# A change to a kernel

A Trainium2 kernel in raw Bass. Each change is traced through the code before it is run; then its result is given, and at the end why.

## The inputs

The reference program's inputs, by name, type and shape:

~~~text
x: float32 [3125, 64]
src: int32 [100000]
dst: int32 [100000]
edge_attr_32: float32 [100000, 32]
edge_attr_64: float32 [100000, 64]
L0_gnn_W1: float32 [5, 64, 128]
L0_gnn_b1: float32 [5, 128]
L0_gnn_W2: float32 [5, 128, 64]
L0_gnn_b2: float32 [5, 64]
L0_gnn_We1: float32 [5, 32, 64]
L0_gnn_be1: float32 [5, 64]
L0_gnn_We2: float32 [5, 64, 64]
L0_gnn_be2: float32 [5, 64]
L0_gnn_res_w: float32 [5]
L0_gnn_dot_scale: float32 [5]
L0_gnn_ln_g: float32 [5, 64]
L0_gnn_ln_b: float32 [5, 64]
L1_gnn_weight: float32 [64, 64]
L1_gnn_bias: float32 [64]
L2_gnn_l1_wq: float32 [64, 128]
L2_gnn_l1_bq: float32 [128]
L2_gnn_l1_wk: float32 [64, 128]
L2_gnn_l1_bk: float32 [128]
L2_gnn_l1_wv: float32 [64, 128]
L2_gnn_l1_bv: float32 [128]
L2_gnn_l1_ws: float32 [64, 64]
L2_gnn_l1_bs: float32 [64]
L2_gnn_l2_wq: float32 [64, 128]
L2_gnn_l2_bq: float32 [128]
L2_gnn_l2_wk: float32 [64, 128]
L2_gnn_l2_bk: float32 [128]
L2_gnn_l2_wv: float32 [64, 128]
L2_gnn_l2_bv: float32 [128]
L2_gnn_l2_ws: float32 [64, 64]
L2_gnn_l2_bs: float32 [64]
~~~

## The kernel

This version passes the check below. Parts that the changes do not touch are left out, as marked.

~~~python
from contextlib import ExitStack
import concourse.bass as bass
from concourse import mybir
ALU = mybir.AluOpType
ACT = mybir.ActivationFunctionType
F32 = mybir.dt.float32
BF16 = mybir.dt.bfloat16
I32 = mybir.dt.int32
U32 = mybir.dt.uint32
U16 = mybir.dt.uint16
U8 = mybir.dt.uint8
F8 = mybir.dt.float8e4
AX_X = mybir.AxisListType.X
P = 128
N = 3125
D = 64
E = 100000
DA = 32
LAYERS = 5
HEADS = 2
W = -(-N // P)
NP = W * P
TAIL = N - (W - 1) * P
EP = 125
ET = E // EP
GT = 8
QUAD = 4
VP = -(-W // 2)
W2 = 2 * VP
TILES = -(-((E + VP * W * (P - 1)) // P + VP * (QUAD - 1)) // 32) * 32
NG = TILES // GT
U = 4
TRIPS = NG // U
IDS = D + LAYERS * D
ROW = IDS + 2
ROWS = E + P
LN_EPS = 1e-5
FAR = -1e30
HC = HEADS * D
TINY = 2.0 ** -60
FULL = 65535.0
STEEP = 1e28
JB = 4
IB = ET // JB
CC = 20
NCHUNK = IB // CC
CS = 8
SR = 4
QT = IB // CS
QN = JB * QT
PL = -(-LAYERS // 2)
KEEPS = 5
W7 = -(-W // JB)
CH = 4
CHUNKS = [(a, min(a + CH, W)) for a in range(0, W, CH)]
NCH = len(CHUNKS)
KEYS = [(a, min(a + P, ET)) for a in range(0, ET, P)]
G_LAG, S_LAG = 1, 5
RING = 4
PAIRS = NG + 8
CUTS = 4
CW = NP // CUTS
NQ = TILES // QUAD
RAW = 3
KEEP = 5
MADE = GT - KEEP
TURNS = -(-W // 4)
CTS = 4
ROWSUMS = 11
SC = [(a, min(a + 512, NP)) for a in range(0, NP, 512)]
SLOTS = HEADS * len(SC)
class Chain:
    def __init__(self, eng, sem, base=0):
        self.eng, self.sem, self.base, self.n = eng, sem, base, 0
    def __call__(self, ins):
        self.n += 1
        ins.then_inc(self.sem, 1)
        self.eng.wait_ge(self.sem, self.base + self.n)
def graph_kernel(nc, x_in, src_in, dst_in, a32_in, a64_in, w1_in, b1_in, w2_in, b2_in, we1_in, be1_in,
                 we2_in, be2_in, resw_in, dots_in, lng_in, lnb_in, gw_in, gb_in, conv_in, out):
    with ExitStack() as ctx:
        def sb(name, shape, dt=F32):
            return ctx.enter_context(nc.sbuf_tensor(name, shape, dt))
        def sem(name):
            return ctx.enter_context(nc.semaphore(name))
        def dram(name, shape, dt=F32):
            return nc.dram_tensor(name, shape, dt, kind="Internal").ap()
# ... lines 88 to 116 left out
        BIG = 46976
        big = sb("big", [P, BIG])
        ps = ctx.enter_context(nc.psum_tensor("ps", [P, 4096], F32))
        def carver(at=0):
            at = [at]
            def carve(*shape, dt=F32):
                n = 1
                for s in shape:
                    n *= s
                words = -(-n * {F32: 4, I32: 4, U32: 4, BF16: 2, U16: 2, U8: 1}[dt] // 4)
                v = big[:, at[0]:at[0] + words]
                at[0] += words
                assert at[0] <= BIG, (at[0], BIG)
                if dt != F32:
                    v = v.bitcast(dt)
                if len(shape) == 2:
                    v = v.rearrange("p (a b) -> p a b", a=shape[0])
                if len(shape) == 3:
                    v = v.rearrange("p (a b c) -> p a b c", a=shape[0], b=shape[1])
                return v
            carve.at = at
            return carve
        carve = carver()
# ... lines 140 to 144 left out
        after = carver(b_base)
# ... lines 146 to 161 left out
        carve = carver(shared)
# ... lines 163 to 213 left out
        carve = carver(b_base)
# ... lines 215 to 229 left out
        carve = carver()
# ... lines 231 to 236 left out
        tab = carve(W, D)
        tres = carve(W, D)
        tabq = carve(W2, 3 * D, dt=BF16)
        tabp = [tabq[:, 0:W, c * D:(c + 1) * D] for c in range(3)]
        slices = carve(RING, 2, 6 * D, dt=BF16)
        ohsR = carve(RING, 2 * GT * P, dt=U8)
        edge = carve(RING, GT, D)
        hbn = carve(2, 512)
        hidn = carve(2, 512)
        msg = carve(2, 512)
        res = carve(2, 512)
        parts = carve(RING, 3, 512, dt=BF16)
        hot = carve(RING, GT * P, dt=BF16)
        assert carve.at[0] <= BIG - TILES // 2
        carve = carver(c_base)
        hsrc = carve(W, D)
        craw = [carve(NP, dt=U16) for _ in range(RAW)]
        over_full = [carve(NP) for _ in range(2)]
        cfull = [carve(NP) for _ in range(2)]
        lnc = [carve(NP) for _ in range(2)]
        ct = carve(CTS, 512)
        assert carve.at[0] <= BIG - TILES // 2
        carve = carver(c_base)
# ... lines 260 to 276 left out
        def bank(b, n=1):
            return ps[:, b * 512:(b + n) * 512]
        pacc = bank(0, 4)
# ... lines 280 to 348 left out
        tab_res = sem("tab_res")
        tab_mid = sem("tab_mid")
        tab_lo = sem("tab_lo")
        l_chain = sem("l_chain")
        ohs_loaded = [sem(f"ohs_loaded{r}") for r in range(RING // 2)]
        sliced = sem("sliced")
        edge_loaded = [sem(f"edge_loaded{r}") for r in range(RING)]
        edge_pooled = [sem(f"edge_pooled{r}") for r in range(RING)]
        gathered = sem("gathered")
        m_ready = sem("m_ready")
        hi_ready = sem("hi_ready")
        res_ready = sem("res_ready")
        mid_ready = sem("mid_ready")
        lo_ready = sem("lo_ready")
        hot_made = sem("hot_made")
        hot_loaded = [sem(f"hot_loaded{r}") for r in range(RING // 2)]
        craw_loaded = [sem(f"craw_loaded{r}") for r in range(RAW)]
        over_made = sem("over_made")
        cfull_made = sem("cfull_made")
        ln_made = sem("ln_made")
        mask_done = sem("mask_done")
        mask_stored = [sem(f"mask_stored{r}") for r in range(2)]
# ... lines 371 to 377 left out
        scattered = sem("scattered")
# ... lines 379 to 404 left out
        PHASES = ["sorted", "unpacked", "L0", "L1", "conv0", "conv1"]
        def barrier(eng, name):
            eng.drain().then_inc(ended, 1)
            eng.wait_ge(ended, 5 * (PHASES.index(name) + 1))
        PE, DVE, SP = mybir.EngineType.PE, mybir.EngineType.DVE, mybir.EngineType.SP
        POOL, SCALAR = mybir.EngineType.Pool, mybir.EngineType.Activation
        SP_SHARE, POOL_SHARE, ACT_SHARE = (0, 3), (3, 6), (6, 8)
        SOFT = 16 * (POOL_SHARE[1] - POOL_SHARE[0])
        HARD = 16 * GT - SOFT
        CLAMPED = "the table was clamped when it was made on the chip"
        def hold(eng):
            eng.nop(nofuse=True)
        def nodes(t):
            return t.rearrange("(w p) f -> p w f", p=P)
        def flat(t):
            return t.rearrange("p w f -> p (w f)")
        def row_of(v, w):
            return v.rearrange("(o f) -> o f", o=1).to_broadcast([P, w])
        def over(v, n):
            return v.unsqueeze(2).to_broadcast([v.shape[0], v.shape[1], n])
        def each(v, n):
            return v.unsqueeze(1).to_broadcast([v.shape[0], n, v.shape[1]])
        conv = [conv_in[0:8], conv_in[8:16]]
        WEIGHT_DMAS = 8
        EDGE_DMAS = 4 + 2 * LAYERS + 1
        CONV_DMAS = 8
        class Step:
            def __init__(self, t, r):
                self.t, self.r = t, r
            def lag(self, k):
                return Step(self.t + (self.r - k) // U, (self.r - k) % U)
            @property
            def known(self):
                return isinstance(self.t, int)
            @property
            def i(self):
                return self.t * U + self.r
            def live(self, k=0):
                g = self.lag(k)
                return not g.known or 0 <= g.i < NG
        def steps(eng, body):
            for i in range(2 * U):
                body(Step(i // U, i % U))
            with eng.Fori(2, TRIPS) as t:
                for r in range(U):
                    body(Step(t, r))
            for i in range(NG, NG + S_LAG):
                body(Step(i // U, i % U))
        def past(i, k):
            return not isinstance(i, int) or i >= k
        def chunk(t, j, k):
            return t + (j + k) // JB, (j + k) % JB
        def starts(engine, t, lo, hi):
            n = (hi - lo) * U
            _, v = nc.values_load_multi_w_load_instructions(
                offs[0:1, bass.ds(t * n + lo * NG, n)], engines=(engine,), min_val=0, max_val=E, skip_runtime_bounds_check_because=CLAMPED)
            return v
        def load_edges(eng, v, s, lo, hi, col, landed):
            for j in range(lo, hi):
                eng.dma_start(edge[:, s.r, j, :], rows[bass.ds(v[s.r * (hi - lo) + j - lo], P), col]).then_inc(landed[s.r], 16)
        def load_ids(eng, v, r, lo, hi, landed):
            for j in range(lo, hi):
                eng.dma_start(rowst[:, r, j, :], rows[bass.ds(v[r * (hi - lo) + j - lo], P), IDS:ROW]).then_inc(landed[r], 16)
        def halves(v, top):
            return [y.with_bounds(min_val=0, max_val=top) for x in v for y in (x & 0xFFFF, x >> 16)]
        def blocks(engine, at):
            _, v = nc.values_load_multi_w_load_instructions(
                pairs[0:1, :, :].rearrange("o a b -> o (a b)")[0:1, bass.ds(at * (GT // 2), GT)], engines=(engine,),
                min_val=0, max_val=((W - 1) * D << 16) + (W - 1) * D, skip_runtime_bounds_check_because=CLAMPED)
            w = halves(v, (W - 1) * D)
            return w[:GT], w[GT:]
        def tables_of(engine, t):
            _, v = nc.values_load_multi_w_load_instructions(
                vtab[0:1, bass.ds(t * (2 * U), 2 * U)], engines=(engine,), min_val=0, max_val=(VP - 1) * 6 * D,
                skip_runtime_bounds_check_because=CLAMPED)
            return v
        def bucket_of(engine, at):
            _, v = nc.values_load_multi_w_load_instructions(
                bucket[0:1, bass.ds(at * (GT // 2), GT)], engines=(engine,), min_val=0,
                max_val=((W * W - 1) << 16) + W * W - 1, skip_runtime_bounds_check_because=CLAMPED)
            return halves(v, W * W - 1)
        @block.sync
        def _(sp):
# ... lines 488 to 491 left out
            def load_stage(t, j):
                tiles = bass.ds(j * IB + t * CS, CS)
                sp.dma_start(stage[0:EP, j, :, 0:D], a64_v[:, tiles, :]).then_inc(stage_loaded[j], 16)
                sp.dma_start(attr[0:EP, j, :, :], a32_v[:, tiles, :]).then_inc(stage_loaded[j], 16)
# ... lines 496 to 517 left out
            def load_keys(t, j):
                r = j % 2
                own = bass.ds(j * QT + t, 1)
                sp.dma_start(keyb[0:EP, r, :], keyT_v[own, :].to_broadcast([EP, CS * EP])).then_inc(key_loaded[r], 16)
                sp.dma_start(blkb[:, r, :], blkT_v[own, :].to_broadcast([P, CS * EP])).then_inc(key_loaded[r], 16)
            load_keys(0, 0)
            load_keys(0, 1)
            def feed(t, j):
                i = t * JB + j
                if not past(i, QN - 2):
                    sp.wait_ge(ranked, i + 1)
                    hold(sp)
                    load_keys(*chunk(t, j, 2))
                if past(i, 1) and not past(i, QN - 3):
                    sp.wait_ge(rows_sent[(j - 1) % JB], (t + (j - 1) // JB) * (16 * CS) + 16 * CS)
                    hold(sp)
                    load_stage(*chunk(t, j, 3))
            def feed_more(t, j):
                i = t * JB + j
                sp.wait_ge(ranked, i + 1)
                hold(sp)
                load_keys(*chunk(t, j, 2))
                sp.wait_ge(rows_sent[(j - 1) % JB], (t + (j - 1) // JB) * (16 * CS) + 16 * CS)
                hold(sp)
                load_stage(*chunk(t, j, 3))
# ... lines 543 to 553 left out
            def store_unpacked(t, r):
                i = t * U + r
                sp.wait_ge(ohs_kept, i * 4 + 4)
                hold(sp)
                sp.dma_start(ohsD[bass.ds(i, 1)].rearrange("o p f -> (o p) f"), ohsT[:, r % 2, :]).then_inc(unpacked_stored[r % 2], 16)
                sp.wait_ge(hots_ready, i * 2 + 2)
                sp.wait_ge(ohd_made, i + 1)
                hold(sp)
                sp.dma_start(ohdD[bass.ds(i, 1)].rearrange("o p f -> (o p) f"),
                             ohD[:, r % 2, 0:KEEP, :].rearrange("p a b -> p (a b)")).then_inc(dst_stored[r % 2], 16)
# ... lines 564 to 588 left out
            def load_group(s):
                sp.dma_start(ohsR[:, s.r:s.r + 2, :], ohsD[bass.ds(s.i, 2)].rearrange("g p f -> p g f")).then_inc(ohs_loaded[s.r // 2], 16)
            def load_hot(s, base):
                if not s.known or s.i >= RING:
                    sp.wait_ge(scattered, base + s.lag(RING).i + 2)
                    hold(sp)
                sp.dma_start(hot[:, s.r:s.r + 2, 0:KEEP * P], ohdD[bass.ds(s.i, 2)].rearrange("g p f -> p g f")).then_inc(hot_loaded[s.r // 2], 16)
# ... lines 596 to 622 left out
                def layer(v):
                    v = v[bass.ds(l, 1)]
                    return v.rearrange("o a b -> (o a) b") if len(v.shape) == 3 else v
# ... lines 626 to 668 left out
        def _(pool):
# ... lines 670 to 715 left out
            def half_hots(t, r):
                i = t * U + r
                pool.wait_ge(ids_masked, i + 1)
                if past(i, 2):
                    pool.wait_ge(half_done, i * 2 - 2)
                    pool.wait_ge(dst_stored[r % 2], t * 32 + 16 * (r // 2))
                hold(pool)
                for m in range(QUAD, GT):
                    last = pool.tensor_scalar(ohD[:, r % 2, m, :], iota1b[:, 0:P], idm[:, r % 2, GT + m:GT + m + 1], None, ALU.is_equal)
                last.then_inc(ohd_made, 1)
            def more_ids(t, r, v):
                pool.wait_ge(ids_masked, t * U + (r + 1))
                hold(pool)
                load_ids(pool, v, r, *POOL_SHARE, row_pooled)
# ... lines 730 to 749 left out
            def edges(base, col):
                def one(s, v):
                    if not s.known or s.i >= RING:
                        pool.wait_ge(m_ready, base + s.lag(RING).i + 1)
                        hold(pool)
                    load_edges(pool, v, s, *POOL_SHARE, col, edge_pooled)
# ... lines 756 to 771 left out
        def _(act):
            for k, (a, b) in enumerate(KEYS):
                act.wait_ge(key_turned, 2 * k + 1)
                act.copy(keyS[0:b - a, k, :], pC[0:b - a, 0:EP]).then_inc(key_kept, 1)
                act.wait_ge(key_turned, 2 * k + 2)
                act.copy(blkS[0:b - a, k, 0:EP], pD[0:b - a, 0:EP]).then_inc(key_kept, 1)
            for s in range(NCHUNK):
                act.wait_ge(counted, s + 1)
                act.copy(cnt[:, s * CC:(s + 1) * CC, :], pAB[s % 2][:, 0:CC * W].rearrange("p (c w) -> p c w", c=CC)).then_inc(count_kept, 1)
            act.wait_ge(edge_weights, 16 * EDGE_DMAS)
            ups = ps[:, 0:2048].rearrange("p (b f) -> p b f", b=4)
            def bias(t, j, p):
                at = (t * JB + j) * 3 + p
                n = P if p < 2 else D
                act.wait_ge(e_up, at + 1)
                if past(at, 2):
                    act.wait_ge(e_act, at - 1)
                act.activation(hb[0:n, (j + p) % 2, :, :], ups[0:n, :, 0:2 * EP], ACT.Identity, bias=be1[0:n, p:p + 1]).then_inc(e_biased, 1)
            def keep_edges(t, j, m):
                act.wait_ge(e_down, (t * JB + j) * KEEPS + m + 1)
                got = bank(4 + m % 2)[0:EP, :]
                if m < 4:
                    to = stage[0:EP, j, 4 * (m % 2):4 * (m % 2) + 4, D + (m // 2) * P:D + (m // 2 + 1) * P]
                    act.copy(to, got.rearrange("p (a f) -> p a f", a=4)).then_inc(e_kept, 1)
                else:
                    act.copy(stage[0:EP, j, :, D + 2 * P:IDS], got.rearrange("p (a f) -> p a f", a=CS)).then_inc(e_kept, 1)
            def stage_ids(t, j):
                tiles = bass.ds(j * IB + t * CS, CS)
                act.wait_ge(slot_ready, t * JB + (j + 1))
                act.copy(sidx[0:EP, j, :], slotf[0:EP, tiles])
                act.copy(stage[0:EP, j, :, IDS:ROW], ids[0:EP, tiles, :]).then_inc(stage_ready, 1)
            def fill(t, j):
                i = t * JB + j
                act.wait_ge(attr_turned, i + 1)
                if past(i, 2):
                    act.wait_ge(e_up, i * 3 - 3)
                act.copy(attT[:, j % 2, :], bank(7)[:, 0:2 * EP]).then_inc(attr_kept, 1)
                bias(t, j, 0)
                if past(i, 1):
# ... lines 811 to 828 left out
            def keep(t, r):
# ... lines 830 to 839 left out
                if r == U - 1:
                    act.wait_ge(ohs_kept, i * 4 + 4)
                    act.copy(dq.rearrange("p q k -> p (q k)")[:, bass.ds(t * (4 * U), 4 * U)], dqr).then_inc(dq_kept, 1)
                    act.wait_ge(dq_kept, t + 1)
            def more_ids(t, r, v):
                act.wait_ge(ids_masked, t * U + (r + 1))
                hold(act)
                load_ids(act, v, r, *ACT_SHARE, row_loaded)
# ... lines 848 to 867 left out
            barrier(act, "unpacked")
            def root(nth):
                act.wait_ge(var_ready, nth)
                act.activation(st[:, 4, :], st[:, 3, :], ACT.Sqrt).then_inc(root_ready, 1)
            def copy_turned(first):
                for k, (a, b) in enumerate(CHUNKS):
                    act.wait_ge(n_turned, first + (k + 1))
                    act.copy(xT[:, a * P:b * P], pT[k % 2][0:D, 0:(b - a) * P]).then_inc(n_copied, 1)
            def table_parts(nth, all_ready):
                act.wait_ge(tab_ready, all_ready)
                act.copy(tabp[0], tab).then_inc(tab_hi, 1)
                act.wait_ge(tab_res, nth + 1)
                act.copy(tabp[1], tres).then_inc(tab_mid, 1)
            def upper(s, base, positive):
                if s.lag(2).live():
                    g = s.lag(2)
                    act.wait_ge(m_ready, base + g.i + 1)
                    if not g.known or g.i >= RING:
                        act.wait_ge(scattered, base + g.lag(RING).i + 1)
                    if positive:
                        act.activation(parts[:, g.r, 0, :], msg[:, g.r % 2, :], ACT.Relu).then_inc(hi_ready, 1)
                    else:
                        act.copy(parts[:, g.r, 0, :], msg[:, g.r % 2, :]).then_inc(hi_ready, 1)
            def middle(s, base):
                if s.live(3):
                    g = s.lag(3)
                    act.wait_ge(res_ready, base + g.i + 1)
                    act.copy(parts[:, g.r, 1, :], res[:, g.r % 2, :]).then_inc(mid_ready, 1)
            def edge_pass(base, positive, col):
                v = list(starts(SCALAR, 0, *ACT_SHARE))
                for r in range(U):
                    load_edges(act, v, Step(0, r), *ACT_SHARE, col, edge_loaded)
                def body(s):
                    if s.r == 0 and (not s.known or RING <= s.i < NG):
                        hold(act)
                        v[:] = starts(SCALAR, s.t, *ACT_SHARE)
                    upper(s, base, positive)
                    if not s.known or RING <= s.i < NG:
                        hold(act)
                        load_edges(act, v, s, *ACT_SHARE, col, edge_loaded)
                    middle(s, base)
                steps(act, body)
            with act.Fori(0, LAYERS) as l:
                copy_turned(l * NCH)
                act.wait_ge(weights, l * (16 * WEIGHT_DMAS) + 16 * WEIGHT_DMAS)
                for k, (a, b) in enumerate(CHUNKS):
                    act.wait_ge(n_up, l * NCH + (k + 1))
                    if k >= 2:
                        act.wait_ge(n_act, l * NCH + (k - 1))
                    n = (b - a) * P
                    act.activation(hbn[:, k % 2, 0:n], pacc[:, (k % 2) * 512:(k % 2) * 512 + n], ACT.Identity, bias=cols[:, 0:1]).then_inc(n_biased, 1)
                table_parts(l, l * NCH + NCH)
                act.wait_ge(w_free, l + 1)
# ... lines 921 to 926 left out
            def find_over(w, c):
                act.wait_ge(craw_loaded[w % RAW], 16 * (w // RAW + 1))
                if w >= 2:
                    act.wait_ge(cfull_made, (w - 2) * CUTS + c + 1)
                span = slice(c * CW, (c + 1) * CW)
                act.activation(over_full[w % 2][:, span], craw[w % RAW][:, span], ACT.Relu, bias=step2[:, 2:3]).then_inc(over_made, 1)
            def log_counts(w, c):
                act.wait_ge(cfull_made, w * CUTS + c + 1)
                if c == 0 and w >= 2:
                    act.wait_ge(mask_stored[w % 2], 16 * (w // 2))
                span = slice(c * CW, (c + 1) * CW)
                act.activation(lnc[w % 2][:, span], cfull[w % 2][:, span], ACT.Ln, scale=2.0, bias=tiny[:, 0:1]).then_inc(ln_made, 1)
            def keep_counts(w, k):
                tau = w * TURNS + k
                if k % 2 == 0:
                    n = min(4, W - 4 * k) * P
                    act.wait_ge(ct_turned, tau + 1)
                    if tau >= CTS:
                        act.wait_ge(ct_used, tau - CTS + 1)
                    act.copy(ct[:, tau % CTS, 0:n], bank(tau % 4)[:, 0:n]).then_inc(ct_kept_a, 1)
            for k in range(2 * CUTS):
                find_over(k // CUTS, k % CUTS)
# ... lines 949 to 960 left out
            for n in range(2):
# ... lines 962 to 969 left out
                def exps(w, h):
                    at = n * W + w
                    act.wait_ge(bias_ready, at + 1)
                    act.activation(sm[:, w % 2, h, :], sm[:, w % 2, h, :], ACT.Exp, bias=nbias[:, w % 2, h:h + 1],
                                   accum_out=den[:, w % 2, h:h + 1]).then_inc(exp_made, 1)
                def keep_turned(w, slot):
                    tau = (n * W + w) * SLOTS + slot
                    if tau % 2:
                        b = slot % len(SC)
                        cols_n = min(4, W - 4 * b) * P
                        act.wait_ge(p_turned, tau + 1)
                        if tau >= 4:
                            act.wait_ge(pt_used, tau - 3)
                        act.copy(pt[:, tau % 4, 0:cols_n], bank(4 + tau % 2)[:, 0:cols_n]).then_inc(p_kept_a, 1)
                for w in range(W + 1):
                    for slot in range(SLOTS):
# ... lines 986 to 996 left out
        def _(pe):
# ... lines 998 to 1021 left out
            def turn_attr(t, j):
                i = t * JB + j
                pe.wait_ge(stage_loaded[j], t * 32 + 32)
                if past(i, 1):
                    pe.wait_ge(attr_kept, i)
                own = attr[0:EP, j, :, :].rearrange("p c f -> p (c f)")
                for k in range(2):
                    last = pe.transpose(bank(7)[:, k * EP:(k + 1) * EP], own[:, k * P:(k + 1) * P], ident[0:EP, 0:EP])
                last.then_inc(attr_turned, 1)
            def look_up(t, j):
                i = t * JB + j
                pe.wait_ge(lhot_made, i + 1)
                if past(i, 1):
                    pe.wait_ge(slot_ready, i)
                for c in range(CS):
                    last = pe.matmul(bank(6)[:, c * 2 * W:(c + 1) * 2 * W], lhot[:, j % 2, c * EP:c * EP + P],
                                     tabh.rearrange("p i k w -> p (i k w)")[:, bass.ds(t * (CS * 2 * W) + c * 2 * W, 2 * W)], start=True, stop=True)
                last.then_inc(looked, 1)
            def edge_up(t, j, p):
                at = (t * JB + j) * 3 + p
                n = P if p < 2 else D
                if past(at, 1):
                    pe.wait_ge(e_biased, at)
                for c in range(4):
                    last = pe.matmul(bank(c)[0:n, 0:2 * EP], we1[c * DA:(c + 1) * DA, p, 0:n], attT[c * DA:(c + 1) * DA, j % 2, :],
                                     start=True, stop=True)
                last.then_inc(e_up, 1)
# ... lines 1049 to 1066 left out
            def sort_step(t, j):
                turn_attr(t, j)
                look_up(t, j)
                i = t * JB + j
                pe.wait_ge(attr_kept, i + 1)
                edge_up(t, j, 0)
                if past(i, 1):
                    edge_down(*chunk(t, j, -1), 2)
                edge_up(t, j, 1)
                edge_down(t, j, 0)
                edge_up(t, j, 2)
                edge_down(t, j, 1)
# ... lines 1079 to 1117 left out
            def turn(src, first):
                for k, (a, b) in enumerate(CHUNKS):
                    if k >= 2:
                        pe.wait_ge(n_copied, first + (k - 1))
                    hold(pe)
                    for w in range(a, b):
                        last = pe.transpose(pT[k % 2][0:D, (w - a) * P:(w - a + 1) * P], src[:, w, :], ident[:, :])
                    last.then_inc(n_turned, 1)
            def open_sums():
                for b in range(4):
                    pe.matmul(bank(b), zerob[:, :], zerob[:, 0:1].to_broadcast([P, 512]), start=True, stop=False, skip_group_check=True)
            def gather_ready(g, base, nth):
                pe.wait_ge(ohs_loaded[g.r // 2], (nth * TRIPS + g.t) * 16 + 16)
                pe.wait_ge(sliced, base + g.i + 1)
                if not g.known or g.i >= RING:
                    pe.wait_ge(m_ready, base + g.lag(RING).i + 1)
                hold(pe)
            def gather(g, j):
                q = j // QUAD
                for k in range(2):
                    at = ((q * 2 + k) * QUAD + j % QUAD) * P
                    for c in range(3):
                        last = pe.matmul(pG[g.r][:, j * D:(j + 1) * D], ohsR[:, g.r, at:at + P].bitcast(F8),
                                         slices[:, g.r, q, (3 * k + c) * D:(3 * k + c + 1) * D],
                                         start=(k + c == 0), stop=(k + c == 3))
                return last
            def scatter_ready(g, base, nth):
                pe.wait_ge(lo_ready, base + g.i + 1)
                pe.wait_ge(hot_made, base + g.i + 1)
                pe.wait_ge(hot_loaded[g.r // 2], (nth * TRIPS + g.t) * 16 + 16)
            def scatter(g, j, w):
                for c in range(3):
                    last = pe.matmul(pacc[:, bass.ds(w[j], D)], hot[:, g.r, j * P:(j + 1) * P], parts[:, g.r, c, j * D:(j + 1) * D],
                                     start=False, stop=False, skip_group_check=True)
                return last
            def turn_over(s, w, base, nth):
                to, of = s.lag(S_LAG), s.lag(G_LAG)
                if s.live(S_LAG):
                    scatter_ready(to, base, nth)
                if s.live(G_LAG):
                    gather_ready(of, base, nth)
                for j in range(GT):
                    if s.live(G_LAG):
                        got = gather(of, j)
                    if s.live(S_LAG):
                        put = scatter(to, j, w)
                if s.live(G_LAG):
                    got.then_inc(gathered, 1)
                if s.live(S_LAG):
                    put.then_inc(scattered, 1)
            with pe.Fori(0, LAYERS) as l:
                pe.wait_ge(x_ready, l + 1)
                turn(x, l * NCH)
                pe.wait_ge(weights, l * (16 * WEIGHT_DMAS) + 16 * WEIGHT_DMAS)
                def node_up(k):
                    a, b = CHUNKS[k]
                    pe.wait_ge(n_copied, l * NCH + (k + 1))
                    if k >= 2:
                        pe.wait_ge(n_biased, l * NCH + (k - 1))
                    pe.matmul(pacc[:, (k % 2) * 512:(k % 2) * 512 + (b - a) * P], w1[:, :], xT[:, a * P:b * P], start=True, stop=True).then_inc(n_up, 1)
                node_up(0)
                for k, (a, b) in enumerate(CHUNKS):
# ... lines 1180 to 1187 left out
                open_sums()
                pe.wait_ge(tab_lo, l + 1)
                hold(pe)
                two = []
                def body(s):
                    if s.r % 2 == 0:
                        two[:] = blocks(PE, s.i)
                    turn_over(s, two[s.r % 2], l * NG, l)
                steps(pe, body)
                pe.drain().then_inc(summed, 1)
            barrier(pe, "L0")
            def plain_pass(base, nth):
                two = []
                def body(s):
                    if s.r % 2 == 0:
                        two[:] = blocks(PE, s.i)
                    turn_over(s, two[s.r % 2], base, nth)
                steps(pe, body)
                pe.drain().then_inc(summed, 1)
# ... lines 1207 to 1216 left out
            EVEN, ODD = (TURNS + 1) // 2, TURNS // 2
            def kept(tau):
                w, k = tau // TURNS, tau % TURNS
                if k % 2:
                    pe.wait_ge(ct_kept_v, w * ODD + k // 2 + 1)
                else:
                    pe.wait_ge(ct_kept_a, w * EVEN + k // 2 + 1)
            def turn_counts(w, k):
                tau = w * TURNS + k
                if k == 0:
                    pe.wait_ge(cfull_made, (w + 1) * CUTS)
                if tau >= 4:
                    kept(tau - 4)
                for a, v in enumerate(range(4 * k, min(4 * k + 4, W))):
                    last = pe.transpose(bank(tau % 4)[:, a * P:(a + 1) * P], cfull[w % 2][:, v * P:(v + 1) * P], ident[:, :])
                last.then_inc(ct_turned, 1)
            def sum_rows(w, k):
                tau = w * TURNS + k
                kept(tau)
                if k == 0 and w >= 2:
                    pe.wait_ge(row_taken, w - 1)
                for a, v in enumerate(range(4 * k, min(4 * k + 4, W))):
                    last = pe.matmul(bank(4 + w % 2)[:, 0:D], ct[:, tau % CTS, a * P:(a + 1) * P], hsrc[:, v, :], start=(v == 0), stop=(v == W - 1))
                last.then_inc(ct_used, 1)
                if k == TURNS - 1:
                    pe.nop(nofuse=True)
                    pe.drain().then_inc(row_summed, 1)
            pe.wait_ge(tab_ready, (LAYERS + 1) * NCH)
            AHEAD = 2
# ... lines 1246 to 1265 left out
                def scores(w, c, h):
                    sigma = (n * W + w) * SLOTS + 2 * c + h
                    a, b = SC[c]
                    if sigma >= 4:
                        pe.wait_ge(s_taken, sigma - 3)
                    pe.matmul(bank(sigma % 4)[:, 0:b - a], qT[h * D:(h + 1) * D, w * P:(w + 1) * P], kT[h * D:(h + 1) * D, a:b],
                              start=True, stop=True).then_inc(s_made, 1)
                def turn_p(w, slot):
                    tau = (n * W + w) * SLOTS + slot
                    h, b = slot // len(SC), slot % len(SC)
                    pe.wait_ge(exp_made, (n * W + w) * 2 + h + 1)
                    if tau >= 2:
                        pe.wait_ge((p_kept_v, p_kept_a)[tau % 2], tau // 2)
                    for i, v in enumerate(range(4 * b, min(4 * b + 4, W))):
                        last = pe.transpose(bank(4 + tau % 2)[:, i * P:(i + 1) * P], sm[:, w % 2, h, v * P:(v + 1) * P], ident[:, :])
                    last.then_inc(p_turned, 1)
# ... lines 1282 to 1306 left out
            open_sums()
            pe.wait_ge(tab_lo, LAYERS + 1)
            plain_pass(LAYERS * NG, LAYERS)
        @block.vector
        def _(dve):
# ... lines 1312 to 1393 left out
            def leaky(t, j, p):
                i = t * JB + j
                at = i * 3 + p
                n = P if p < 2 else D
                dve.wait_ge(e_biased, at + 1)
                if past(at, 2):
                    dve.wait_ge(e_down, i * KEEPS + (-1, 0, 2)[p])
                k = (j + p) % 2
                dve.scalar_tensor_tensor(hid[0:n, k, :, :], hb[0:n, k, :, :], 0.1, hb[0:n, k, :, :], ALU.mult, ALU.max).then_inc(e_act, 1)
# ... lines 1403 to 1480 left out
            def two_in_one(to, of, shift):
                of = of.rearrange("o (a b) -> o a b", b=2)
                chain(dve.tensor_scalar(to, of[:, :, 0], shift, None, ALU.logical_shift_left))
                chain(dve.tensor_scalar(of[:, :, 1], of[:, :, 1], shift + 16, None, ALU.logical_shift_left))
                chain(dve.tensor_tensor(to, to, of[:, :, 1], ALU.bitwise_or))
# ... lines 1486 to 1507 left out
            def count_tiles(t, r):
# ... lines 1509 to 1512 left out
                for m in range(GT):
# ... lines 1514 to 1516 left out
                    if past(i, 1) or m:
                        dve.wait_ge(c_added[(m - 1) % GT], i + (1 if m else 0))
                    dve.tensor_tensor(own, own, bank(4 + m // 2)[:, m % 2 * 2 * P:(m % 2 + 1) * 2 * P], ALU.add).then_inc(c_added[m], 1)
                    if not past(i, NG - 1) or not isinstance(i, int):
# ... lines 1521 to 1551 left out
            chain(dve.tensor_copy(x0, x))
            def norm(ch, to, affine, nth):
                ch(dve.tensor_reduce(st[:, 0, :], t1, AX_X, ALU.add))
                ch(dve.tensor_scalar(st[:, 1, :], st[:, 0, :], 1.0 / D, None, ALU.mult))
# ... lines 1556 to 1558 left out
                dve.tensor_scalar(st[:, 3, :], st[:, 2, :], 1.0 / D, LN_EPS, ALU.mult, ALU.add).then_inc(var_ready, 1)
                dve.wait_ge(root_ready, nth)
                ch(dve.reciprocal(st[:, 5, :], st[:, 4, :]))
                ch(dve.tensor_tensor(to, t1, over(st[:, 5, :], D), ALU.mult))
# ... lines 1563 to 1565 left out
            sums = pacc[:, 0:W * D]
            def table_parts(nth):
                dve.wait_ge(tab_hi, nth + 1)
                dve.tensor_tensor(tres, tab, tabp[0], ALU.subtract).then_inc(tab_res, 1)
                dve.wait_ge(tab_mid, nth + 1)
                dve.tensor_tensor(tabp[2], tres, tabp[1], ALU.subtract).then_inc(tab_lo, 1)
                dve.wait_ge(tab_lo, nth + 1)
            def remake(s, base):
                if s.live(2):
                    g = s.lag(2)
                    if not g.known or g.i >= RING:
                        dve.wait_ge(scattered, base + g.lag(RING).i + 1)
                        hold(dve)
                    dve.tensor_tensor(hot[:, g.r, KEEP * P:].rearrange("p (a b) -> p a b", a=MADE), each(iota1b[:, 0:P], MADE),
                                      over(dstl[:, bass.ds(g.i * GT + KEEP, MADE)], P), ALU.is_equal).then_inc(hot_made, 1)
            names = []
            def slice_tables(s, base):
                if s.live(0):
                    if s.r == 0:
                        hold(dve)
                        names[:] = tables_of(DVE, s.t)
                    if not s.known or s.i >= RING:
                        dve.wait_ge(gathered, base + s.lag(RING).i + 1)
                        hold(dve)
                    for q in range(2):
                        last = dve.tensor_copy(slices[:, s.r, q, :], flat(tabq)[:, bass.ds(names[s.r * 2 + q], 6 * D)])
                    last.then_inc(sliced, 1)
            def message(s, base, kind, nth):
                if s.live(2):
                    g = s.lag(2)
                    dve.wait_ge(gathered, base + g.i + 1)
                    if not g.known or g.i >= 2:
                        dve.wait_ge(res_ready, base + g.lag(2).i + 1)
                    got = pG[g.r][:, :]
                    if kind == "edge":
                        dve.wait_ge(edge_loaded[g.r], (nth * TRIPS + g.t) * HARD + HARD)
                        dve.wait_ge(edge_pooled[g.r], (nth * TRIPS + g.t) * SOFT + SOFT)
                        dve.tensor_tensor(msg[:, g.r % 2, :], got, edge[:, g.r, :, :].rearrange("p c f -> p (c f)"), ALU.mult).then_inc(m_ready, 1)
                    else:
                        dve.wait_ge(edge_loaded[g.r], (nth * TRIPS + g.t) * HARD + HARD)
                        dve.wait_ge(edge_pooled[g.r], (nth * TRIPS + g.t) * SOFT + SOFT)
                        dve.tensor_tensor(msg[:, g.r % 2, :], got, edge[:, g.r, :, :].rearrange("p c f -> p (c f)"), ALU.add).then_inc(m_ready, 1)
            def rest(s, base, kind):
                if s.live(3):
                    g = s.lag(3)
                    dve.wait_ge(hi_ready, base + g.i + 1)
                    if not g.known or g.i >= 2:
                        dve.wait_ge(lo_ready, base + g.lag(2).i + 1)
                    if kind == "relu":
                        dve.scalar_tensor_tensor(res[:, g.r % 2, :], msg[:, g.r % 2, :], 0.0, parts[:, g.r, 0, :], ALU.max, ALU.subtract).then_inc(res_ready, 1)
                    else:
                        dve.tensor_tensor(res[:, g.r % 2, :], msg[:, g.r % 2, :], parts[:, g.r, 0, :], ALU.subtract).then_inc(res_ready, 1)
            def lower(s, base):
                if s.live(4):
                    g = s.lag(4)
                    dve.wait_ge(mid_ready, base + g.i + 1)
                    dve.tensor_tensor(parts[:, g.r, 2, :], res[:, g.r % 2, :], parts[:, g.r, 1, :], ALU.subtract).then_inc(lo_ready, 1)
            chain(dve.memset(tabq[:, W:, :], 0.0))
            dve.drain().then_inc(x_ready, 1)
            dve.drain().then_inc(w_free, 1)
            END = 11
            with dve.Fori(0, LAYERS) as l:
                dve.wait_ge(weights, l * (16 * WEIGHT_DMAS) + 16 * WEIGHT_DMAS)
                def node_act(k):
                    n = (CHUNKS[k][1] - CHUNKS[k][0]) * P
                    dve.wait_ge(n_biased, l * NCH + (k + 1))
                    if k >= 2:
                        dve.wait_ge(n_down, l * NCH + (k - 1))
                    dve.scalar_tensor_tensor(hidn[:, k % 2, 0:n], hbn[:, k % 2, 0:n], 0.1, hbn[:, k % 2, 0:n], ALU.mult, ALU.max).then_inc(n_act, 1)
                node_act(0)
                for k, (a, b) in enumerate(CHUNKS):
                    if k + 1 < NCH:
                        node_act(k + 1)
                    dve.wait_ge(n_down, l * NCH + (k + 1))
                    dve.tensor_tensor(tab[:, a:b, :], pAB[k % 2][:, 0:(b - a) * D].rearrange("p (w f) -> p w f", w=b - a),
                                      each(rowb[:, 0, :], b - a), ALU.add).then_inc(tab_ready, 1)
                table_parts(l)
                def body(s):
                    slice_tables(s, l * NG)
                    message(s, l * NG, "edge", l)
                    rest(s, l * NG, "edge")
                    lower(s, l * NG)
                    remake(s, l * NG)
                steps(dve, body)
                lc = Chain(dve, l_chain, l * END)
                lc(dve.tensor_tensor(scale[:, :], cols[:, 2:3], cols[:, 3:4], ALU.mult))
                dve.wait_ge(summed, l + 1)
                lc(dve.scalar_tensor_tensor(flat(t1), sums, scale[:, 0:1], flat(x), ALU.mult, ALU.add))
                norm(lc, x, True, l + 1)
                assert lc.n == END
                hold(dve)
                dve.drain().then_inc(x_ready, 1)
                dve.drain().then_inc(w_free, 1)
            chain(dve.tensor_tensor(t1, x0, x, ALU.add))
            norm(chain, x, False, LAYERS + 1)
            barrier(dve, "L0")
            def plain_pass(base, kind):
                def body(s):
                    slice_tables(s, base)
                    message(s, base, kind, LAYERS)
                    rest(s, base, kind)
                    lower(s, base)
                    remake(s, base)
                steps(dve, body)
            chain(dve.tensor_tensor(t2, x, over(deg[:, 0, :], D), ALU.mult))
            dve.drain().then_inc(x_ready, 1)
            for k, (a, b) in enumerate(CHUNKS):
                dve.wait_ge(n_down, LAYERS * NCH + k + 1)
                dve.tensor_copy(flat(hsrc[:, a:b, :]), pAB[k % 2][:, 0:(b - a) * D]).then_inc(tab_ready, 1)
            def add_over(w, c):
                dve.wait_ge(over_made, w * CUTS + c + 1)
                if c == 0 and w >= 2:
                    dve.wait_ge(ct_turned, (w - 1) * TURNS)
                    dve.wait_ge(ln_made, (w - 1) * CUTS)
                span = slice(c * CW, (c + 1) * CW)
                dve.scalar_tensor_tensor(cfull[w % 2][:, span], over_full[w % 2][:, span], excess[:, 0:1], craw[w % RAW][:, span], ALU.mult, ALU.add).then_inc(cfull_made, 1)
            def keep_counts(w, k):
                tau = w * TURNS + k
                if k % 2:
                    n = min(4, W - 4 * k) * P
                    dve.wait_ge(ct_turned, tau + 1)
                    if tau >= CTS:
                        dve.wait_ge(ct_used, tau - CTS + 1)
                    dve.tensor_copy(ct[:, tau % CTS, 0:n], bank(tau % 4)[:, 0:n]).then_inc(ct_kept_v, 1)
            def make_mask(w, c):
                dve.wait_ge(ln_made, w * CUTS + c + 1)
                span = slice(c * CW, (c + 1) * CW)
                dve.scalar_tensor_tensor(lnc[w % 2][:, span], lnc[w % 2][:, span], STEEP, lnc[w % 2][:, span], ALU.mult, ALU.min).then_inc(mask_done, 1)
            def take_row(w):
                dve.wait_ge(row_summed, w + 1)
                dve.tensor_scalar(t1[:, w, :], bank(4 + w % 2)[:, 0:D], deg[:, 1, w:w + 1], None, ALU.mult).then_inc(row_taken, 1)
# ... lines 1697 to 1715 left out
            for n in range(2):
# ... lines 1717 to 1726 left out
                def take_scores(w, c, h):
                    sigma = (n * W + w) * SLOTS + 2 * c + h
                    a, b = SC[c]
                    if c + h == 0:
                        dve.wait_ge(mask_loaded[w % 2], 16 * (n * len(range(w % 2, W, 2)) + w // 2 + 1))
                        if w >= 2:
                            dve.wait_ge(p_turned, (n * W + w - 1) * SLOTS)
                    dve.wait_ge(s_made, sigma + 1)
                    dve.tensor_tensor_reduce(out=sm[:, w % 2, h, a:b], in0=bank(sigma % 4)[:, 0:b - a], in1=mask[w % 2][:, a:b],
                                             scale=1.0, scalar=FAR, op0=ALU.add, op1=ALU.max,
                                             accum_out=smx[:, w % 2, h, c:c + 1]).then_inc(s_taken, 1)
                def take_max(w):
                    dve.wait_ge(s_taken, (n * W + w + 1) * SLOTS)
                    dve.tensor_reduce(mxg[:, w % 2, :], smx[:, w % 2, :, 0:len(SC)], AX_X, ALU.max).then_inc(max_chain, 1)
                    dve.wait_ge(max_chain, n * W + w + 1)
                    dve.tensor_scalar(nbias[:, w % 2, :], mxg[:, w % 2, :], -1e20, -1.0, ALU.max, ALU.mult).then_inc(bias_ready, 1)
                def keep_turned(w, slot):
                    tau = (n * W + w) * SLOTS + slot
                    if tau % 2 == 0:
                        b = slot % len(SC)
                        cols_n = min(4, W - 4 * b) * P
                        dve.wait_ge(p_turned, tau + 1)
                        if tau >= 4:
                            dve.wait_ge(pt_used, tau - 3)
                        dve.tensor_copy(pt[:, tau % 4, 0:cols_n], bank(4 + tau % 2)[:, 0:cols_n]).then_inc(p_kept_v, 1)
# ... lines 1752 to 1793 left out
_CONV = [f"L2_gnn_l{l}_{a}{b}" for l in (1, 2) for b in "qkvs" for a in "wb"]
_INS = ["x", "src", "dst", "edge_attr_32", "edge_attr_64"] + [
    f"L0_gnn_{k}" for k in ("W1", "b1", "W2", "b2", "We1", "be1", "We2", "be2", "res_w", "dot_scale", "ln_g", "ln_b")
] + ["L1_gnn_weight", "L1_gnn_bias"] + _CONV
def kernel(**inputs):
# ... lines 1799 to 1803 left out
    for name in _INS:
        a = np.ascontiguousarray(inputs[name])
        arrays[f"in_{name}"] = a
        args.append(nc.dram_tensor(f"in_{name}", a.shape, mybir.dt.from_np(a.dtype), kind="ExternalInput").ap())
    out = nc.dram_tensor("out_0", (N, D), F32, kind="ExternalOutput").ap()
# ... lines 1809 to 1813 left out
~~~

## The check

Each version is built for the chip and then run in the instruction-level simulator with its race detector on. The run must end, and the outputs must be finite and agree with the reference within bounds. A version can fail by a data race, a semaphore race, a deadlock, NaN or inf, wrong values, a read of memory that it has not written, or a refusal by the build. The simulator fills memory that was never written with NaN and refuses most reads of bytes that still belong to an earlier tile.

## Change 1, to the kernel above

~~~diff
--- before.py
+++ after.py
@@ -243,9 +243,7 @@
         edge = carve(RING, GT, D)
         hbn = carve(2, 512)
         hidn = carve(2, 512)
-        msg = carve(2, 512)
-        res = carve(2, 512)
-        parts = carve(RING, 3, 512, dt=BF16)
+        parts = carve(RING * 3, 512)
         hot = carve(RING, GT * P, dt=BF16)
         assert carve.at[0] <= BIG - TILES // 2
         carve = carver(c_base)
@@ -358,7 +356,6 @@
         m_ready = sem("m_ready")
         hi_ready = sem("hi_ready")
         res_ready = sem("res_ready")
-        mid_ready = sem("mid_ready")
         lo_ready = sem("lo_ready")
         hot_made = sem("hot_made")
         hot_loaded = [sem(f"hot_loaded{r}") for r in range(RING // 2)]
@@ -418,6 +415,10 @@
             return t.rearrange("(w p) f -> p w f", p=P)
         def flat(t):
             return t.rearrange("p w f -> p (w f)")
+        def part(g, c):
+            return parts[:, g.r * 3 + c, :]
+        def upper_half(v):
+            return v.bitcast(BF16).rearrange("p (a b) -> p a b", b=2)[:, :, 1]
         def row_of(v, w):
             return v.rearrange("(o f) -> o f", o=1).to_broadcast([P, w])
         def over(v, n):
@@ -878,34 +879,39 @@
                 act.copy(tabp[0], tab).then_inc(tab_hi, 1)
                 act.wait_ge(tab_res, nth + 1)
                 act.copy(tabp[1], tres).then_inc(tab_mid, 1)
-            def upper(s, base, positive):
+                act.wait_ge(tab_mid, nth + 1)
+                act.wait_ge(tab_lo, nth + 1)
+            def slice_tables(s, base, names):
+                if not s.known or s.i >= RING:
+                    act.wait_ge(gathered, base + s.lag(RING).i + 1)
+                    hold(act)
+                for q in range(2):
+                    last = act.copy(slices[:, s.r, q, :], flat(tabq)[:, bass.ds(names[s.r * 2 + q], 6 * D)])
+                last.then_inc(sliced, 1)
+            def rectify(s, base):
                 if s.lag(2).live():
                     g = s.lag(2)
                     act.wait_ge(m_ready, base + g.i + 1)
-                    if not g.known or g.i >= RING:
-                        act.wait_ge(scattered, base + g.lag(RING).i + 1)
-                    if positive:
-                        act.activation(parts[:, g.r, 0, :], msg[:, g.r % 2, :], ACT.Relu).then_inc(hi_ready, 1)
-                    else:
-                        act.copy(parts[:, g.r, 0, :], msg[:, g.r % 2, :]).then_inc(hi_ready, 1)
-            def middle(s, base):
-                if s.live(3):
-                    g = s.lag(3)
-                    act.wait_ge(res_ready, base + g.i + 1)
-                    act.copy(parts[:, g.r, 1, :], res[:, g.r % 2, :]).then_inc(mid_ready, 1)
+                    act.activation(part(g, 0), part(g, 1), ACT.Relu).then_inc(hi_ready, 1)
             def edge_pass(base, positive, col):
                 v = list(starts(SCALAR, 0, *ACT_SHARE))
+                names = list(tables_of(SCALAR, 0))
                 for r in range(U):
                     load_edges(act, v, Step(0, r), *ACT_SHARE, col, edge_loaded)
                 def body(s):
                     if s.r == 0 and (not s.known or RING <= s.i < NG):
                         hold(act)
+                        names[:] = tables_of(SCALAR, s.t)
                         v[:] = starts(SCALAR, s.t, *ACT_SHARE)
-                    upper(s, base, positive)
+                    if s.live():
+                        slice_tables(s, base, names)
+                    if positive:
+                        rectify(s, base)
                     if not s.known or RING <= s.i < NG:
-                        hold(act)
+                        if not s.known or s.i >= RING:
+                            act.wait_ge(m_ready, base + s.lag(RING).i + 1)
+                            hold(act)
                         load_edges(act, v, s, *ACT_SHARE, col, edge_loaded)
-                    middle(s, base)
                 steps(act, body)
             with act.Fori(0, LAYERS) as l:
                 copy_turned(l * NCH)
@@ -1147,7 +1153,7 @@
                 pe.wait_ge(hot_loaded[g.r // 2], (nth * TRIPS + g.t) * 16 + 16)
             def scatter(g, j, w):
                 for c in range(3):
-                    last = pe.matmul(pacc[:, bass.ds(w[j], D)], hot[:, g.r, j * P:(j + 1) * P], parts[:, g.r, c, j * D:(j + 1) * D],
+                    last = pe.matmul(pacc[:, bass.ds(w[j], D)], hot[:, g.r, j * P:(j + 1) * P], upper_half(part(g, c)[:, j * D:(j + 1) * D]),
                                      start=False, stop=False, skip_group_check=True)
                 return last
             def turn_over(s, w, base, nth):
@@ -1578,48 +1584,34 @@
                         hold(dve)
                     dve.tensor_tensor(hot[:, g.r, KEEP * P:].rearrange("p (a b) -> p a b", a=MADE), each(iota1b[:, 0:P], MADE),
                                       over(dstl[:, bass.ds(g.i * GT + KEEP, MADE)], P), ALU.is_equal).then_inc(hot_made, 1)
-            names = []
-            def slice_tables(s, base):
-                if s.live(0):
-                    if s.r == 0:
-                        hold(dve)
-                        names[:] = tables_of(DVE, s.t)
-                    if not s.known or s.i >= RING:
-                        dve.wait_ge(gathered, base + s.lag(RING).i + 1)
-                        hold(dve)
-                    for q in range(2):
-                        last = dve.tensor_copy(slices[:, s.r, q, :], flat(tabq)[:, bass.ds(names[s.r * 2 + q], 6 * D)])
-                    last.then_inc(sliced, 1)
             def message(s, base, kind, nth):
                 if s.live(2):
                     g = s.lag(2)
                     dve.wait_ge(gathered, base + g.i + 1)
-                    if not g.known or g.i >= 2:
-                        dve.wait_ge(res_ready, base + g.lag(2).i + 1)
+                    if not g.known or g.i >= RING:
+                        dve.wait_ge(scattered, base + g.lag(RING).i + 1)
                     got = pG[g.r][:, :]
                     if kind == "edge":
                         dve.wait_ge(edge_loaded[g.r], (nth * TRIPS + g.t) * HARD + HARD)
                         dve.wait_ge(edge_pooled[g.r], (nth * TRIPS + g.t) * SOFT + SOFT)
-                        dve.tensor_tensor(msg[:, g.r % 2, :], got, edge[:, g.r, :, :].rearrange("p c f -> p (c f)"), ALU.mult).then_inc(m_ready, 1)
+                        dve.tensor_tensor(part(g, 0), got, edge[:, g.r, :, :].rearrange("p c f -> p (c f)"), ALU.mult).then_inc(m_ready, 1)
                     else:
                         dve.wait_ge(edge_loaded[g.r], (nth * TRIPS + g.t) * HARD + HARD)
                         dve.wait_ge(edge_pooled[g.r], (nth * TRIPS + g.t) * SOFT + SOFT)
-                        dve.tensor_tensor(msg[:, g.r % 2, :], got, edge[:, g.r, :, :].rearrange("p c f -> p (c f)"), ALU.add).then_inc(m_ready, 1)
+                        dve.tensor_tensor(part(g, 1), got, edge[:, g.r, :, :].rearrange("p c f -> p (c f)"), ALU.add).then_inc(m_ready, 1)
             def rest(s, base, kind):
                 if s.live(3):
                     g = s.lag(3)
-                    dve.wait_ge(hi_ready, base + g.i + 1)
-                    if not g.known or g.i >= 2:
-                        dve.wait_ge(lo_ready, base + g.lag(2).i + 1)
                     if kind == "relu":
-                        dve.scalar_tensor_tensor(res[:, g.r % 2, :], msg[:, g.r % 2, :], 0.0, parts[:, g.r, 0, :], ALU.max, ALU.subtract).then_inc(res_ready, 1)
+                        dve.wait_ge(hi_ready, g.i + 1)
                     else:
-                        dve.tensor_tensor(res[:, g.r % 2, :], msg[:, g.r % 2, :], parts[:, g.r, 0, :], ALU.subtract).then_inc(res_ready, 1)
+                        dve.wait_ge(m_ready, base + g.i + 1)
+                    dve.tensor_tensor(part(g, 1), part(g, 0), upper_half(part(g, 0)), ALU.subtract).then_inc(res_ready, 1)
             def lower(s, base):
                 if s.live(4):
                     g = s.lag(4)
-                    dve.wait_ge(mid_ready, base + g.i + 1)
-                    dve.tensor_tensor(parts[:, g.r, 2, :], res[:, g.r % 2, :], parts[:, g.r, 1, :], ALU.subtract).then_inc(lo_ready, 1)
+                    dve.wait_ge(res_ready, base + g.i + 1)
+                    dve.tensor_tensor(part(g, 2), part(g, 1), upper_half(part(g, 1)), ALU.subtract).then_inc(lo_ready, 1)
             chain(dve.memset(tabq[:, W:, :], 0.0))
             dve.drain().then_inc(x_ready, 1)
             dve.drain().then_inc(w_free, 1)
@@ -1641,7 +1633,6 @@
                                       each(rowb[:, 0, :], b - a), ALU.add).then_inc(tab_ready, 1)
                 table_parts(l)
                 def body(s):
-                    slice_tables(s, l * NG)
                     message(s, l * NG, "edge", l)
                     rest(s, l * NG, "edge")
                     lower(s, l * NG)
@@ -1661,7 +1652,6 @@
             barrier(dve, "L0")
             def plain_pass(base, kind):
                 def body(s):
-                    slice_tables(s, base)
                     message(s, base, kind, LAYERS)
                     rest(s, base, kind)
                     lower(s, base)
~~~

### Trace

1. The diff, in order.
   - Carve: `msg`, `res` and the bf16 `parts` go; `parts = carve(RING * 3, 512)` is fp32, and `hot` moves up.
   - Semaphores: `mid_ready` goes.
   - Helpers: `part(g, c)` and `upper_half(v)`.
   - ACT `table_parts`: two extra waits, on `tab_mid` and `tab_lo`.
   - ACT: `slice_tables` arrives, writing `slices` and raising `sliced`. `upper` becomes `rectify`, and `middle` goes.
   - ACT `edge_pass`: loads `names` and gains an explicit `m_ready` wait before edge loads.
   - PE `scatter`: its moving operand becomes the upper half of a part.
   - DVE: `slice_tables` goes; `message`, `rest` and `lower` use `parts`, with other waits.

2. Space. The old trio took 1024 + 1024 + 3072 = 5120 words and the new `parts` takes 6144, so growth is 4 KiB. The printed carves of this layout now sum to 1600 + 1600 + 2496 + 1536 + 2048 + 2048 + 1024 + 1024 + 6144 + 2048 = 21568 words. The limit is 46976 - 576 = 46400. Lines 231 to 236 are left out, so the exact start is unseen. The count layout at `c_base` prints 1600 + 4800 + 6400 + 6400 + 6400 + 2048 = 27648 words under the same assert. The remaining headroom here is 24832 words for the unseen front. Nothing printed suggests an overflow.

3. Operands. `part(g, c)` is `[128, 512]` fp32 with unit inner step. Its bitcast is `[128, 1024]` bf16, and the view with `b=2` and index 1 is `[128, 512]` with a step of two bf16 elements. The start is 2 bytes past a word. Is that legal? The Trainium skill's SBUF page requires a start at a multiple of the element size, which 2 bytes is. In `scatter` the slice is 64 columns first, so the moving view is `[128, 64]`, still bf16 against bf16 `hot`. Later dims step along the partition only. DVE gets an fp32 and a bf16 SBUF input, the same dtype pair as the old `rest`, both from partition 0. No operand here is refused.

4. Values. Index 1 of each little-endian word is the high 16 bits, which is bf16 by truncation. Does truncation lose digits? An fp32 has 24 significand bits. `part 0` minus its upper half is exact with at most 16 bits. `part 1` minus its upper half leaves at most 8 bits, and these fit bf16, so truncating `part 2` loses nothing. PE sums the upper halves of all three, which gives the message. For the relu pass, `message` puts the sum in `part(g, 1)`, `rectify` writes `part(g, 0)`, and `rest` overwrites `part(g, 1)` from `part(g, 0)`. For the edge pass, `message` writes `part(g, 0)` directly. Both chains write each part before its reader.

5. Slot reuse of `parts`. NG is 1152 / 8 = 144. Group 4 uses slot 0, and `message` waits `scattered >= base + 1`, the end of group 0's scatter. Group 3 and below do not wait. In layer l+1, what orders those against layer l's scatters? DVE passed `dve.wait_ge(summed, l + 1)`, raised by `pe.drain()`, so the slots are free. At a middle group 40, the wait is base + 37, group 36, the same slot. At group 143 it is base + 140, group 139.

6. DVE read-after-write. The skill's VectorE page says a same-engine read needs a semaphore. `rest` waits `m_ready >= base + g.i + 1` for edges, and `lower` waits `res_ready >= base + g.i + 1`. For relu, `rest` waits `hi_ready >= g.i + 1`; ACT raises it only after its own `m_ready` wait. This also orders ACT's read of `part(g, 1)` before DVE's overwrite. ACT's overwrite of `part(g, 0)` follows the old scatter, because `m_ready` followed DVE's `scattered` wait.

7. `hi_ready` has no `base`. Is that wrong for base = 5 * 144 = 720? `rectify` runs only `if positive`, so edge passes no longer raise it, provided the unseen calls pass False for them. The printed relu user is one `plain_pass(LAYERS * NG, LAYERS)` on PE. With one positive pass, group 0 needs 1 and group 143 needs 144, which match. The call lines on ACT are left out, but positivity is likely tied to "relu".

8. `names` on ACT. Before the loop, trip 0's eight values serve steps 0 to 3. At step 4, `s.r == 0` and `RING <= s.i < NG`, so trip 1 is loaded. Inside the loop `s.known` is false and each r = 0 reloads. Steps 144 to 148 are not live and slice nothing. Index `s.r * 2 + q` reaches 7. The old DVE loads used the same table; who writes `vtab` is left out. ACT's load comes after it waits `tab_ready` from DVE, hence after DVE's earlier work.

9. Table bytes. ACT now reads all of `tabq`. Plane 0 and plane 1 are its own writes: plane 0 is covered through `tab_hi`, then DVE's `tab_res`, and plane 1 by the new `act.wait_ge(tab_mid, nth + 1)`. Plane 2 is DVE's, covered by `tab_lo`. The zero pad `tabq[:, W:, :]` was chained on DVE before `x_ready`, long before `tab_ready`. Could the `tab_lo` wait lock up? DVE needs only `tab_mid` between `tab_res` and `tab_lo`, and ACT has issued it. That cycle does not exist.

10. `slices` reuse. ACT at step s waits `gathered >= base + s - 3`, group s-4, the same slot. For steps 0 to 3 of a later layer, DVE's `summed` wait precedes `tab_ready`, which ACT waited for. Only the second copy raises `sliced`. The skill's PSUM page says ScalarE's queue is strict FIFO, and `stage_ids` increments on the last of two copies likewise. In the next layer ACT's table writes follow its own reads, and DVE's plane 2 follows `tab_mid` of that layer.

11. Edge reuse. Formerly `upper` at step s had waited for group s-2, covering group s-4. With `rectify` absent in edge passes that cover is gone, and the new line `act.wait_ge(m_ready, base + s.lag(RING).i + 1)` restores it before slot s.r is refilled. DVE passes its `edge_loaded` waits before raising that `m_ready`, so the next increments cannot meet the old wait.

12. Deadlock. Take step s = 20. PE gathers 19 and scatters 15. Gather 19 needs `sliced` 19 (ACT step 19) and `m_ready` 15 (DVE step 17). Scatter 15 needs `lo_ready` 15 (DVE step 19). DVE step 19 forms message 17, which needs gather 17 (PE step 18) and `scattered` 13 (PE step 18). Its `rest` on 16 needs `hi_ready` 16 (ACT step 18). ACT step 19 slices after gather 15 (PE step 16), rectifies 17 after DVE step 19, and refills edges after `m_ready` 15. Slicing 19 precedes that rectify in ACT order, so gather 19 does not wait on it. All edges go backward. In the tail, lag 4 reaches group 143 at step 147 and PE scatters it at 148.

13. Removed waits. `message` dropped `res_ready`, which guarded the two `msg` slots; these no longer exist. `rest` dropped `lo_ready`, which guarded `res`; step 5's `scattered` wait replaces it. `scatter` sees all three parts through `lo_ready`, since DVE passed `res_ready` and `m_ready` or `hi_ready` first.

14. Weighing. No fault was found. The riskiest new access is ACT reading `tabq` to fill `slices`, closed by `act.wait_ge(tab_lo, nth + 1)` and the `gathered` wait. What stays open is the unseen start of the layout and the unseen `edge_pass` calls. The forecast is that the version passes.

Verdict before the run: it passes the check (chance of passing: 86 in 100).

### Result

The version passed the check. It also gave the right result on a Trainium2 chip.

## Why change 1 passed

A near version failed with a data race:

~~~text
RaceCondition: Single-core race (core 0)
READ(big) without proper synchronization with prior op WRITE(big) which is Activation instruction #2055, but this READ is only synchronized with Activation instructions through #2054.
Prior Instruction I-3986 : ACT TensorCopy wait:S[tab_res]>=R[Activation_tmp_3983] out=[dt.bfloat16@big_set+25664:[[93952, 128], [192, 25], [1, 64]]] in=[dt.float32@big_set+11200:[[46976, 128], [1, 1600]]]  update:S[tab_mid]++1
Current Instruction I-4083 : ACT TensorCopy out=[dt.bfloat16@big_set+30592:[[93952, 128], [1, 384]]] in=[dt.bfloat16@big_set:R[Activation_tmp_4088][[93952, 128], [1, 384]]] 
~~~

From that version to this one:

~~~diff
--- before.py
+++ after.py
@@ -880,4 +880,6 @@
                 act.wait_ge(tab_res, nth + 1)
                 act.copy(tabp[1], tres).then_inc(tab_mid, 1)
+                act.wait_ge(tab_mid, nth + 1)
+                act.wait_ge(tab_lo, nth + 1)
             def slice_tables(s, base, names):
                 if not s.known or s.i >= RING:
~~~

The change moves the copy of `tabq` into `slices` from DVE to ACT. It could most easily have broken where ACT reads `tabq` back: plane 1 is ACT's own write, `act.copy(tabp[1], tres).then_inc(tab_mid, 1)`, and plane 2 is DVE's, signalled by `tab_lo`.

The near version lacks the two waits. Its message names the pair: I-3986, the ACT copy that waits on `tab_res` and raises `tab_mid`, and I-4083, an ACT copy of 384 elements per partition whose source is at a register offset of `big`, which fits the read `flat(tabq)[:, bass.ds(names[s.r * 2 + q], 6 * D)]` into `slices[:, s.r, q, :]`, with `6 * D` = 384. The read is ordered with ACT only through #2054, while the write is #2055. So the rule, from the message, is that an earlier instruction on the same engine does not order a later read of its output; a wait that covers it or an explicit drain must.

In the passing version `act.wait_ge(tab_mid, nth + 1)` orders plane 1, and `act.wait_ge(tab_lo, nth + 1)` orders plane 2. By the code, DVE raises `tab_lo` only after its own `tab_mid` wait, so the second wait also implies the first. Before the change, DVE did the slicing after `dve.wait_ge(tab_mid, nth + 1)` and `dve.wait_ge(tab_lo, nth + 1)`, which protected it there.

The trace in hindsight. The forecast was right. Step 9 decided it: it names plane 1 as ACT's own write and closes it with the new `tab_mid` wait, which is the pair in the message.

Step 10 rests partly on "ScalarE's queue is strict FIFO" for two copies with one increment. The near version's message is a different case, an ACT read of ACT's own output with no wait that covers it between, so it does not speak against that step. The pass shows that the checker accepts the increment on the last copy.

Step 12 says "All edges go backward" after one middle step, but one edge it lists, ACT step 19 rectifying 17 after DVE step 19, stays within a step; the run's ending settles the doubt for the simulator, and the chip run agrees.

Steps 2, 7 and 8 rested on left-out lines: the layout's start, the `edge_pass` calls, the writer of `vtab`. The pass settles those doubts for this build.

To carry over. When a copy moves to another engine, list each writer of the bytes it reads, the new engine's own earlier writes included, and find on that engine a wait that covers each one, or, for its own writes, an explicit drain.
